# Pacing of the GpSimd indirect scatter of routed token rows to DRAM

A Trainium2 kernel in raw Bass, reviewed for correctness before it was run.

## The reference

~~~python
import numpy as np
import jax
import jax.numpy as jnp
def _softmax(x, axis=-1):
    return jax.nn.softmax(x, axis=axis)
def _gelu(x):
    return jax.nn.gelu(x, approximate=True)
def _silu(x):
    return jax.nn.silu(x)
def _sigmoid(x):
    return jax.nn.sigmoid(x)
def _layernorm(x, axis=-1, eps=1e-05):
    m = jnp.mean(x, axis=axis, keepdims=True)
    v = jnp.var(x, axis=axis, keepdims=True)
    return (x - m) / jnp.sqrt(v + eps)
def _scatter_add(tgt, idx, src, axis=0):
    return tgt.at[idx].add(src)
def _segment_sum(src, seg, n):
    return jax.ops.segment_sum(src, seg, n)
kernel_name = 'mk_sandwich_d1_jaxref_r8_e04fa8'
def setup_inputs(seed: int=0):
    np.random.seed(seed)
    _w = jnp.asarray
    def _L0_attn_setup():
        import jax, jax.numpy as jnp
        import numpy as np
        DIM = 256
        HIDDEN = 256
        HEADS = 4
        HD = HIDDEN // HEADS
        EPS = 1e-06
        BATCH = 4
        SEQ = 256
        key = jax.random.key(seed)
        k0, k1, k2, k3 = jax.random.split(key, 4)
        s = 0.02
        x = jax.random.normal(k0, (BATCH, SEQ, DIM), dtype=jnp.float32)
        W_in = jax.random.normal(k1, (HIDDEN, DIM), dtype=jnp.float32) * s
        W_gate = jax.random.normal(k2, (4 * HIDDEN, HIDDEN), dtype=jnp.float32) * s
        b_gate = jnp.zeros((4 * HIDDEN,), dtype=jnp.float32)
        rms_w = jnp.ones((HD,), dtype=jnp.float32)
        W_out = jax.random.normal(k3, (DIM, HIDDEN), dtype=jnp.float32) * s
        return {'x': x, 'W_in': W_in, 'W_gate': W_gate, 'b_gate': b_gate, 'rms_w': rms_w, 'W_out': W_out}
    _L0_attn_in = _L0_attn_setup()
    def _L0_ffn_setup():
        import jax, jax.numpy as jnp
        import numpy as np
        ALPHA = 1.702
        LIMIT = 7.0
        TOP_K = 4
        B, S, H = (1, 128, 256)
        E, D = (16, 256)
        key = jax.random.key(seed)
        ks = jax.random.split(key, 7)
        s = 0.02
        return {'hidden_states': jax.random.normal(ks[0], (B, S, H), dtype=jnp.float32), 'router_weight': jax.random.normal(ks[1], (E, H), dtype=jnp.float32) * s, 'router_bias': jax.random.normal(ks[2], (E,), dtype=jnp.float32) * s, 'gate_up_proj': jax.random.normal(ks[3], (E, H, 2 * D), dtype=jnp.float32) * s, 'gate_up_proj_bias': jax.random.normal(ks[4], (E, 2 * D), dtype=jnp.float32) * s, 'down_proj': jax.random.normal(ks[5], (E, D, H), dtype=jnp.float32) * s, 'down_proj_bias': jax.random.normal(ks[6], (E, H), dtype=jnp.float32) * s}
    _L0_ffn_in = _L0_ffn_setup()
    _d = {'L0_attn_x': _L0_attn_in['x'], 'L0_attn_W_in': _L0_attn_in['W_in'], 'L0_attn_W_gate': _L0_attn_in['W_gate'], 'L0_attn_b_gate': _L0_attn_in['b_gate'], 'L0_attn_rms_w': _L0_attn_in['rms_w'], 'L0_attn_W_out': _L0_attn_in['W_out'], 'L0_ffn_router_weight': _L0_ffn_in['router_weight'], 'L0_ffn_router_bias': _L0_ffn_in['router_bias'], 'L0_ffn_gate_up_proj': _L0_ffn_in['gate_up_proj'], 'L0_ffn_gate_up_proj_bias': _L0_ffn_in['gate_up_proj_bias'], 'L0_ffn_down_proj': _L0_ffn_in['down_proj'], 'L0_ffn_down_proj_bias': _L0_ffn_in['down_proj_bias']}
    _x0 = _d['L0_attn_x']
    _d['L0_attn_x'] = jax.random.normal(jax.random.fold_in(jax.random.key(seed), 1), (16, 256, 256), dtype=_x0.dtype)
    del _x0
    return _d
def reference(L0_attn_x, L0_attn_W_in, L0_attn_W_gate, L0_attn_b_gate, L0_attn_rms_w, L0_attn_W_out, L0_ffn_router_weight, L0_ffn_router_bias, L0_ffn_gate_up_proj, L0_ffn_gate_up_proj_bias, L0_ffn_down_proj, L0_ffn_down_proj_bias):
    def _L0_attn_ref(x, W_in, W_gate, b_gate, rms_w, W_out):
        import jax, jax.numpy as jnp
        import numpy as np
        DIM = 256
        HIDDEN = 256
        HEADS = 4
        HD = HIDDEN // HEADS
        EPS = 1e-06
        BATCH = 4
        SEQ = 256
        B, L, _ = x.shape
        xp = x @ W_in.T
        gates = xp @ W_gate.T + b_gate
        gates = gates.reshape(B, L, HEADS, 4 * HD).transpose(0, 2, 1, 3)
        i_g, f_g, o_g, c_t = jnp.split(gates, 4, axis=-1)
        i_g = jnp.exp(i_g)
        f_g = jax.nn.sigmoid(f_g)
        o_g = jax.nn.sigmoid(o_g)
        c_t = jnp.tanh(c_t)
        tm = lambda a: jnp.moveaxis(a, 2, 0)
        def step(c, g):
            i, f, o, cd = g
            c = f * c + i * cd
            c_norm = c * jax.lax.rsqrt(jnp.mean(c * c, axis=-1, keepdims=True) + EPS) * rms_w
            h = o * jnp.tanh(c_norm)
            return (c, h)
        c0 = jnp.zeros((B, HEADS, HD), dtype=x.dtype)
        _, hs = jax.lax.scan(step, c0, (tm(i_g), tm(f_g), tm(o_g), tm(c_t)))
        h_out = jnp.moveaxis(hs, 0, 1).reshape(B, L, HIDDEN)
        return h_out @ W_out.T
    def _L0_ffn_ref(hidden_states, router_weight, router_bias, gate_up_proj, gate_up_proj_bias, down_proj, down_proj_bias):
        import jax, jax.numpy as jnp
        import numpy as np
        ALPHA = 1.702
        LIMIT = 7.0
        TOP_K = 4
        B, S, H = (1, 128, 256)
        E, D = (16, 256)
        batch, seq, hdim = hidden_states.shape
        x = hidden_states.reshape(-1, hdim)
        T = x.shape[0]
        logits = x @ router_weight.T + router_bias
        top_val, top_idx = jax.lax.top_k(logits, TOP_K)
        top_val = jax.nn.softmax(top_val, axis=-1)
        router_scores = jnp.zeros_like(logits).at[jnp.arange(T)[:, None], top_idx].set(top_val)
        gate_up = jnp.einsum('th,ehd->etd', x, gate_up_proj) + gate_up_proj_bias[:, None, :]
        gate = gate_up[..., ::2]
        up = gate_up[..., 1::2]
        gate = jnp.minimum(gate, LIMIT)
        up = jnp.clip(up, -LIMIT, LIMIT)
        glu = gate * jax.nn.sigmoid(gate * ALPHA)
        out = jnp.einsum('etd,edh->eth', (up + 1.0) * glu, down_proj) + down_proj_bias[:, None, :]
        out = out * router_scores.T[:, :, None]
        out = out.sum(axis=0)
        return out.reshape(batch, seq, hdim)
    x = L0_attn_x
    x = x + _layernorm(_L0_attn_ref(_layernorm(x, axis=-1), L0_attn_W_in, L0_attn_W_gate, L0_attn_b_gate, L0_attn_rms_w, L0_attn_W_out), axis=-1)
    x = x + _layernorm(_L0_ffn_ref(_layernorm(x, axis=-1), L0_ffn_router_weight, L0_ffn_router_bias, L0_ffn_gate_up_proj, L0_ffn_gate_up_proj_bias, L0_ffn_down_proj, L0_ffn_down_proj_bias), axis=-1)
    return x
_drawn_inputs = setup_inputs
def setup_inputs(seed=0):
    import zlib
    import numpy as np
    out = dict(_drawn_inputs(seed))
    spreads = {'L0_attn_b_gate': (0.0, 0.1), 'L0_attn_rms_w': (1.0, 0.2)}
    factors = {}
    for name, (base, spread) in spreads.items():
        noise = np.random.default_rng([zlib.crc32(name.encode()), seed]).standard_normal(out[name].shape)
        drawn = base * np.exp(spread * noise) if base else spread * noise
        out[name] = jnp.asarray(drawn.astype(out[name].dtype))
    for name, factor in factors.items():
        out[name] = (out[name] * factor).astype(out[name].dtype)
    return out
~~~

## The kernel before

This version passed the check below.

Parts that the change does not touch are left out, as marked.

~~~python
import concourse.bass as bass
from concourse import mybir
from contextlib import ExitStack
import numpy as np
P = 128
BATCH, SEQ, DIM = 16, 256, 256
TOKENS = BATCH * SEQ
HEADS, HD = 4, 64
PAIRS = 2
KT = DIM // P
BLK = 512
BT = BLK // P
NBLK = TOKENS // BLK
NTILE = TOKENS // P
GATES = 4 * DIM
CHUNKS = GATES // P
E, TOPK, FF = 16, 4, 256
ROW = DIM + 2 * E
REGION = TOKENS + P
PAD0 = E * REGION
ZROWS = TOKENS * TOPK
TILES = -(-(ZROWS + E * (P - 1)) // P)
UN = 6
TURNS = -(-TILES // UN)
TILES = TURNS * UN
LIMIT, ALPHA = 7.0, 1.702
LN_EPS, RMS_EPS = 1e-5, 1e-6
MAGIC = float(0x5F3759DF)
ZIN = 8
PART = 1024
PARTS_GU, PARTS_DN = E * KT * 2 * FF // PART, E * KT * DIM // PART
PARTS = PARTS_GU + PARTS_DN
LATE = 6
AHEAD = 3
EARLY_SPLIT = 8
X_BITS, A_BITS = 11, 9
PER_TURN = 96
C_IDENT, C_HALF, C_IOTA, C_BASE, C_DEST, C_SEL = 0, 128, 130, 146, 162, 178
C_TILE = C_SEL + 8 * P
C_TRI16 = C_TILE + TILES
C_PAD = C_TRI16 + E
C_DUMP = C_PAD + ROW
C_LEN = C_DUMP + UN
B_TRI, B_ONE, B_PICK = 0, 128, 256
B_LEN = B_PICK + E * P
def constants():
    c = np.zeros((P, C_LEN), np.float32)
    p = np.arange(P)
    c[:, C_IDENT:C_IDENT + P] = np.eye(P)
    c[:, C_HALF:C_HALF + 2] = (p[:, None] // HD) == np.arange(2)
    c[:, C_IOTA:C_IOTA + E] = np.arange(E)
    c[:, C_BASE:C_BASE + E] = np.arange(E) * REGION
    c[:, C_DEST:C_DEST + BT * TOPK] = (TOPK * (P * np.arange(BT)[None, :, None] + p[:, None, None])
                                       + np.arange(TOPK)).reshape(P, -1)
    for j in range(BT):
        for q in range(PAIRS):
            for half in range(2):
                lo = C_SEL + (j * PAIRS + q) * P + half * HD
                c[j * HEADS + 2 * q + half, lo:lo + HD] = 1.0
    c[:, C_TILE:C_TILE + TILES] = np.arange(TILES)
    c[:E, C_TRI16:C_TRI16 + E] = np.arange(E)[:, None] <= np.arange(E)
    c[:, C_PAD + DIM:C_PAD + DIM + E] = 2 * ZROWS
    c[:, C_DUMP:C_DUMP + UN] = ZROWS + P * np.arange(UN) + p[:, None]
    b = np.zeros((P, B_LEN), np.float32)
    b[:, B_TRI:B_TRI + P] = p[:, None] < p
    b[:, B_ONE:B_ONE + P] = 1.0
    for e in range(E):
        for part in range(3):
            b[32 * part + e, B_PICK + e * P:B_PICK + (e + 1) * P] = 1.0
    return c, b
class Link:
    def __init__(self, eng, sem):
        self.eng, self.sem, self.n, self.turn = eng, sem, 0, 0
    def __call__(self, ins, apart=False):
        ins.then_inc(self.sem, 1)
        self.n += 1
        self.eng.wait_ge(self.sem, self.n + self.turn)
        if apart:
            self.eng.nop(nofuse=True)
    def send(self, ins):
        ins.then_inc(self.sem, 1)
        self.n += 1
        return self.n + self.turn
    def wait(self, count):
        self.eng.wait_ge(self.sem, count)
    def start(self, i, per):
        self.turn, self.per, self.first = i * per, per, self.n
    def stop(self, turns):
        assert self.n - self.first == self.per, (self.n - self.first, self.per)
        self.n, self.turn = self.first + self.per * turns, 0
def build(nc, x, w_in, w_gate, b_gate, rms_w, w_out, w_router, b_router, w_gu, b_gu, w_dn, b_dn,
          cst, cstb, out):
    f32, bf16, f16 = mybir.dt.float32, mybir.dt.bfloat16, mybir.dt.float16
    i32, u32 = mybir.dt.int32, mybir.dt.uint32
    ALU = mybir.AluOpType
    ACT = mybir.ActivationFunctionType
    AX = mybir.AxisListType.X
    ds = bass.ds
    ctx = ExitStack()
    with ctx:
        def sb(name, shape, dt=f32):
            return ctx.enter_context(nc.sbuf_tensor(name, shape, dt))
        def sem(name):
            return ctx.enter_context(nc.semaphore(name))
        routed = nc.dram_tensor("routed", [PAD0 + P, ROW], f32, kind="Internal").ap()
        expert_out = nc.dram_tensor("expert_out", [ZROWS + UN * P, DIM], f32, kind="Internal").ap()
        X = sb("X", [P, NTILE, DIM])
        W = sb("W", [P, (PARTS + AHEAD) * PART])
        K = sb("K", [P, C_LEN])
        KB = sb("KB", [P, B_LEN], bf16)
        Wd = sb("Wd", [P, NTILE, E])
        bias_gu = sb("bias_gu", [P, 2 * FF], bf16)
        Bdn = sb("Bdn", [E, DIM])
        tab_row = sb("tab_row", [1, TILES], i32)
        tab_e = sb("tab_e", [1, TILES], i32)
        tab_pad = sb("tab_pad", [1, E], i32)
        small = sb("small", [P, 1024])
        arena = sb("arena", [P, 11552])
        PS = ctx.enter_context(nc.psum_tensor("PS", [P, 8, 512], f32))
        W16 = W[:, :].bitcast(f16)
        KBf = W[:, 0:B_LEN]
        ident = K[:, C_IDENT:C_IDENT + P]
        triB, oneB = KB[:, B_TRI:B_TRI + P], KB[:, B_ONE:B_ONE + P]
        at = [0]
        def cut(n, parts=P):
            lo = at[0]
            at[0] += n
            assert at[0] <= 11552
            return arena[0:parts, lo:lo + n]
        WcT = cut(KT * GATES).rearrange("p (k g) -> p k g", k=KT)
        WoT = cut(PAIRS * DIM).rearrange("p (k g) -> p k g", k=PAIRS)
        WrT = cut(KT * E).rearrange("p (k g) -> p k g", k=KT)
        xn = cut(BT * DIM).rearrange("p (j d) -> p j d", j=BT)
        xT = cut(KT * BLK).rearrange("p (k t) -> p k t", k=KT)
        stage = at[0]
        g_o = [cut(PAIRS * BLK).rearrange("p (k t) -> p k t", k=PAIRS) for _ in range(2)]
        cell = [cut(PAIRS * BLK).rearrange("p (k t) -> p k t", k=PAIRS) for _ in range(2)]
        WgT = arena[:, stage:stage + KT * GATES].rearrange("p (k g) -> p k g", k=KT)
        WiT = arena[:, stage + KT * GATES:stage + KT * GATES + KT * DIM].rearrange("p (k g) -> p k g", k=KT)
        g_i, g_c, csq, g_f, cn, hT, yn, x2T = [
            W[:, n * PART:(n + 1) * PART].rearrange("p (k t) -> p k t", k=k)
            for n, k in zip((0, 1, *range(PARTS + AHEAD - LATE, PARTS + AHEAD)), (PAIRS,) * 6 + (BT, KT))]
        bias_src = arena[:, stage - KT * BLK - BT * DIM:stage - KT * BLK - BT * DIM + 2 * FF]
        spread = [arena[:, stage - KT * BLK - BT * DIM + 2 * FF + n * P:
                        stage - KT * BLK - BT * DIM + 2 * FF + (n + 1) * P] for n in range(2)]
        bias_rest = arena[:, stage + 2 * PART:stage + 3 * PART]
        junk = cut(PART // 2).bitcast(bf16)
        rows = [cut(BT * ROW).rearrange("p (j d) -> p j d", j=BT) for _ in range(2)]
        at[0] = 0
        xg = [cut(ROW) for _ in range(UN)]
        xh, xl, ah, al = [[cut(DIM // 2).bitcast(f16).rearrange("p (k t) -> p k t", k=KT) for _ in range(2)]
                          for _ in range(4)]
        gate = [cut(FF) for _ in range(2)]
        up = [cut(FF) for _ in range(2)]
        sg = [cut(FF) for _ in range(2)]
        glu = [cut(FF) for _ in range(2)]
        act_ = [cut(FF) for _ in range(2)]
        yb = [cut(DIM) for _ in range(UN)]
        dst = [cut(1).bitcast(u32) for _ in range(UN)]
        dstf = [cut(1) for _ in range(UN)]
        wgt = [cut(1) for _ in range(UN)]
        wraw = [cut(1) for _ in range(UN)]
        zz = [cut(2 * DIM).rearrange("p (u d) -> p u d", u=2) for _ in range(2)]
        sT = [cut(BT * P, E) for _ in range(2)]
        ws = [cut(BT * E).rearrange("p (j e) -> p j e", j=BT) for _ in range(2)]
        yz = [cut(BT * DIM).rearrange("p (j d) -> p j d", j=BT) for _ in range(2)]
        zin = [W[:, n * PART:(n + 1) * PART].rearrange("p (k d) -> p k d", k=TOPK) for n in range(ZIN)]
        zs = [W[:, n * PART:(n + 1) * PART].rearrange("p (u k d) -> p u k d", u=2, k=2)
              for n in range(ZIN, ZIN + ZIN // 2)]
        sat = [0]
        def tiny(n, dt=f32, parts=P):
            lo = sat[0]
            sat[0] += n
            assert sat[0] <= 1024
            v = small[0:parts, lo:lo + n]
            return v if dt == f32 else v.bitcast(dt)
        bG = tiny(CHUNKS)
        rmsw = tiny(1)
        bR = tiny(E)
        mv1 = tiny(NTILE * 2).rearrange("p (j s) -> p j s", s=2)
        r1 = tiny(NTILE)
        nv, na, nb_, ny = tiny(NTILE), tiny(NTILE), tiny(NTILE), tiny(NTILE)
        st2 = tiny(BT * 6).rearrange("p (j s) -> p j s", s=6)
        mv2 = tiny(BT * 2).rearrange("p (j s) -> p j s", s=2)
        mv3 = tiny(BT * 2).rearrange("p (j s) -> p j s", s=2)
        mr1 = tiny(NTILE)
        rs = tiny(BT + BT * HEADS)
        r2, mr2, mr3 = tiny(BT), tiny(BT), tiny(BT)
        rT = tiny(P, parts=BT * HEADS)
        top = tiny(BT * 8).rearrange("p (j s) -> p j s", s=8)
        topi = tiny(BT * 8, u32).rearrange("p (j s) -> p j s", s=8)
        logit = tiny(BT * E).rearrange("p (j s) -> p j s", s=E)
        topf = tiny(BT * TOPK).rearrange("p (j s) -> p j s", s=TOPK)
        wexp = tiny(BT * TOPK).rearrange("p (j s) -> p j s", s=TOPK)
        wsum = tiny(BT)
        dest = tiny(BT * TOPK).rearrange("p (j s) -> p j s", s=TOPK)
        slotf = tiny(BT * TOPK).rearrange("p (j s) -> p j s", s=TOPK)
        slot = [tiny(BT * TOPK, i32) for _ in range(2)]
        nt_col, dl_col, end_col = [tiny(1, parts=E) for _ in range(3)]
        cnt_i = tiny(1, i32, parts=E)
# ... lines 201 to 204 left out
        gu_hi, gu_lo = tiny(1), tiny(1)
        oh = sb("oh", [P, BT, TOPK, E])
        prod = sb("prod", [P, BT, TOPK, E])
        slot_e = sb("slot_e", [P, BT, E])
        chosen = sb("chosen", [P, BT, E], bf16)
# ... lines 210 to 220 left out
        xn_ready, xT_mm, xT_ready = sem("xn_ready"), sem("xT_mm"), sem("xT_ready")
        gate_mm, gate_act, f_ready = sem("gate_mm"), sem("gate_act"), sem("f_ready")
        u_ready = sem("u_ready")
        cell_ready, csq_ready, ms_mm = sem("cell_ready"), sem("csq_ready"), sem("ms_mm")
# ... lines 225 to 231 left out
        slot_ready = sem("slot_ready")
        rows_sent = [sem(f"rows_sent{b}") for b in range(2)]
        rows_free = sem("rows_free")
        v_link = sem("v_link")
# ... lines 236 to 297 left out
        def _(sp):
# ... lines 299 to 343 left out
            for b in range(2):
                sp.wait_ge(rows_sent[b], 16 * BT * TOPK * NBLK // 2)
            def load_tile(j, u):
                r = sp.value_load(tab_row[0:1, ds(j, 1)], min_val=0, max_val=PAD0)
# ... lines 348 to 355 left out
            for u in range(UN):
                sp.wait_ge(y_sent[u], 16 * TURNS)
            z_v = expert_out[0:ZROWS, :].rearrange("(n p k) d -> n p k d", p=P, k=TOPK)
            def load_z(n, u):
                sp.dma_start(zin[u], z_v[ds(n, 1), :, :, :].rearrange("n p k d -> (n p) k d")).then_inc(z_in[u], 16)
# ... lines 361 to 368 left out
        def _(pe):
# ... lines 370 to 383 left out
            def gates(t, c, first):
                if first or c >= 2:
                    pe.wait_ge(gate_act, 8 * t + (c - 1))
                for k in range(KT):
                    if c == 0:
# ... lines 389 to 434 left out
            def ranks(t):
                pe.wait_ge(chosen_ready, t + 1)
                pe.wait_ge(before_ready, t + 1)
                R = PS[:, 7, 256:256 + BT * E].rearrange("p (j e) -> p j e", e=E)
# ... lines 439 to 448 left out
            def step(s, s0, i=None):
                new, mid, old = on(s0, 0), on(s0, 1), on(s0, 2)
                for c in range(CHUNKS):
                    if c == CHUNKS - 1 and on(s0, -1):
                        transposes_x(s + 1)
                    if new:
# ... lines 455 to 459 left out
                    if c == 3 and s0 == NBLK:
                        pe.wait_ge(gate_act, 8 * NBLK)
                        peaks(0)
                    if c == 3 and mid:
# ... lines 464 to 563 left out
        def _(act):
# ... lines 565 to 574 left out
            def gate_chunk(t, c, s0):
# ... lines 576 to 583 left out
                nc.scalar.activation((g_c, g_i, g_f, g_o[s0 % 2])[kind][:, q, :], PS[:, 2 + c % 2, :],
                                     ACT.Exp if kind == 1 else ACT.Tanh, bias=bG[:, c:c + 1],
                                     scale=1.0 if kind < 2 else 0.5).then_inc(gate_act, 1)
                if c == 5:
                    act.wait_ge(gate_act, 8 * t + 6)
                    copy(g_f, g_f, bias=0.5, scale=0.5).then_inc(f_ready, 1)
            def norm_x(t):
# ... lines 591 to 600 left out
                                                X[:, ds(BT * t + j, 1), :].rearrange("p n d -> p (n d)"),
                                                ACT.Identity, bias=mr3[:, j:j + 1], scale=rs[:, j:j + 1])
                last.then_inc(x2_ready, 1)
            def square(t, par, later):
                act.wait_ge(cell_ready, t + 1)
                if later:
                    act.wait_ge(ms_mm, t)
                nc.scalar.activation(csq, cell[par], ACT.Square).then_inc(csq_ready, 1)
            def rms_row(t):
                act.wait_ge(rT_mm, t + 1)
                copy(rT, PS[0:BT * HEADS, 6, P:2 * P]).then_inc(rT_ready, 1)
            def tanh_c(t):
                act.wait_ge(cn_ready, t + 1)
                nc.scalar.activation(cn, cn, ACT.Tanh, scale=rmsw).then_inc(tanh_ready, 1)
            def norm_y(t):
                act.wait_ge(r2_ready, t + 1)
                for j in range(BT):
                    last = nc.scalar.activation(yn[:, j, :], PS[:, 4 + j // 2, (j % 2) * DIM:(j % 2 + 1) * DIM],
                                                ACT.Identity, bias=mr2[:, j:j + 1], scale=r2[:, j:j + 1])
                last.then_inc(yn_ready, 1)
            def evac_x2(t):
                for k in range(KT):
                    act.wait_ge(x2T_mm, 2 * t + (k + 1))
                    copy(x2T[:, k, :], PS[:, k, :]).then_inc(x2T_ready, 1)
            def weights_exp(t):
                act.wait_ge(wdiff, t + 1)
                nc.scalar.activation(wexp, wexp, ACT.Exp).then_inc(wexp_ready, 1)
            def squares(c):
                act.wait_ge(squared, c + 1)
                nc.scalar.activation(junk, source(c), ACT.Square, accum_out=ssq[:, ds(c, 1)]).then_inc(squared, 1)
            def high(c, down):
                act.wait_ge(low_done, c + 1)
                hi, lo = halves(c, down)
                nc.scalar.activation(hi, source(c).rearrange("p (e x) -> p e x", e=2 if down else 1), ACT.Copy,
                                     scale=w_scale[down]).then_inc(high_done, 1)
            def step(s, s0, i=None):
                new, mid, old = on(s0, 0), on(s0, 1), on(s0, 2)
                if s0 == NBLK + 1:
                    act.wait_ge(s_late, 16 * (LATE - 2) // 2)
                    for c in range(PARTS - LATE, PARTS - 2):
                        squares(c)
                for c in range(CHUNKS):
                    if c == 4 and old:
                        evac_x2(s - 2)
                    if c == 4 and mid:
                        tanh_c(s - 1)
                    if c == 0 and mid:
                        square(s - 1, (s0 - 1) % 2, s0 > 1)
                    if c == CHUNKS - 1 and s0 == NBLK:
                        act.wait_ge(scale_ready, 1)
                        for part in range(4):
                            high(part, 0)
                    if c == CHUNKS - 1 and mid:
                        norm_y(s - 1)
                    if c == CHUNKS - 1 and on(s0, -1):
                        act.wait_ge(gate_mm, 8 * s + 8)
                        evac_x(s + 1)
                    if new:
                        gate_chunk(s, c, s0)
                    if c == 1 and on(s0, -1):
                        if s0 < 2:
                            act.wait_ge(r1_ready, s0 + 2)
                        norm_x(s + 1)
                    if c == 3 and mid:
                        rms_row(s - 1)
                    if c == 3 and old:
                        norm_x1(s - 2, s0 % 2)
                    if c == 4 and s0 == NBLK + 1:
                        for part in (4, 5):
                            high(part, 0)
                    if c == 5 and old:
                        weights_exp(s - 2)
                    if c == 5 and s0 == NBLK + 1:
                        for part in range(6, EARLY_SPLIT):
                            high(part, 0)
                    if i is not None and c == 4:
                        if s0 == 3:
                            act.wait_ge(s_moe, 16 * (1 + (PARTS - LATE) // 2))
                        for n in range(4):
                            squares(4 * s + (n - 12))
                if s0 == NBLK - 1:
                    for c in range(PARTS_GU, PARTS - LATE):
                        squares(c)
            act.wait_ge(r1_ready, 1)
            norm_x(0)
            evac_x(0)
            act.wait_ge(half_b, 1)
            steps(act, step)
            act.wait_ge(s_last, 16)
            for c in range(PARTS - 2, PARTS):
                squares(c)
            with act.Fori(0, (PARTS_GU - EARLY_SPLIT) // 4) as i:
                for n in range(EARLY_SPLIT, EARLY_SPLIT + 4):
                    high(4 * i + n, 0)
            act.wait_ge(scale_ready, 2)
            with act.Fori(0, PARTS_DN // 4) as i:
                for n in range(PARTS_GU, PARTS_GU + 4):
                    high(4 * i + n, 1)
            def evac_tile(j, uj):
                act.wait_ge(tr_mm, j + 1)
                copy(xh[uj % 2], PS[:, uj % 2, 0:DIM].rearrange("p (k t) -> p k t", k=KT),
                     scale=float(2 ** X_BITS)).then_inc(xh_ready, 1)
            def tile_step(j, uj, i=None):
                running = i is not None
                if uj == 0:
                    evac_tile(0, 0)
                if running or j + 1 < TILES:
                    evac_tile(j + 1, uj + 1)
                if uj >= 1 and (running or j - 1 < TILES):
                    act.wait_ge(gate_ready, j)
                    nc.scalar.activation(sg[(uj + 1) % 2], gate[(uj + 1) % 2], ACT.Tanh, scale=ALPHA / 2).then_inc(sg_ready, 1)
                if uj >= 2 and (running or j - 2 < TILES):
                    act.wait_ge(aT_mm, j - 1)
                    copy(ah[uj % 2], PS[:, 4 + uj % 2, 0:FF].rearrange("p (k t) -> p k t", k=KT),
                         scale=act_scale).then_inc(ah_ready, 1)
                if uj >= 3:
                    u = (uj - 3) % UN
                    act.wait_ge(dst_ready, j - 2)
                    if uj - 3 >= UN:
                        turn = (uj - 3) // UN
                        act.wait_ge(y_sent[u], 16 * i + 16 * turn if running else 16 * turn)
                    act.wait_ge(y2_mm, j - 2)
                    copy(yb[u], PS[:, 6 + (uj + 1) % 2, 0:DIM], scale=wgt[u]).then_inc(y2_ready, 1)
            tiles(act, tile_step)
            def store(g):
                act.wait_ge(yo_ready, g + 1)
                act.dma_start(out_v[:, ds(BT * g, BT), :], X[:, ds(BT * g, BT), :]).then_inc(out_sent, 16)
            def stage_weights(g, b):
                copy(ws[b], Wd[:, ds(BT * g, BT), :]).then_inc(ws_ready, 1)
            def evac_weights(g, b):
                act.wait_ge(sT_mm, g + 1)
                copy(sT[b], PS[0:E, b, :]).then_inc(sT_ready, 1)
            for g in range(2):
                stage_weights(g, g)
            for g in range(NBLK + 2):
                b = g % 2
                if g < NBLK:
                    evac_weights(g, b)
                if g + 2 < NBLK:
                    stage_weights(g + 2, b)
                if g >= 2:
                    act.wait_ge(rz_ready, g - 1)
                    for u in range(BT):
                        last = nc.scalar.activation(
                            yz[b][:, u, :], PS[:, 2 + 2 * b + u // 2, (u % 2) * DIM:(u % 2 + 1) * DIM],
                            ACT.Identity, bias=mr2[:, u:u + 1], scale=r2[:, u:u + 1])
                    last.then_inc(yz_ready, 1)
                if g >= 3:
                    store(g - 3)
            store(NBLK - 1)
        @block.gpsimd
        def _(pool):
            def wait(s, n):
                pool.wait_ge(s, n)
                if not isinstance(n, int):
                    pool.nop(nofuse=True)
            def scatter(t):
                b = t % 2
                pool.wait_ge(slot_ready, t + 1)
                for jk in range(BT * TOPK):
                    if t + 4 < NBLK and jk % 3 == 0:
                        pool.wait_ge(gate_act, CHUNKS * (t + 3) + 5 + jk // 3)
                    idx = slot[b][:, jk:jk + 1].bitcast(u32)
                    pool.indirect_dma_start(routed, bass.IndirectOffsetOnAxis(ap=idx, axis=0),
                                            rows[b][:, jk // TOPK, :], None).then_inc(rows_sent[b], 16)
                pool.wait_ge(rows_sent[b], 16 * BT * TOPK * (t // 2 + 1))
                pool.sem_inc(rows_free, 1)
            for t in range(NBLK):
                scatter(t)
            pool.wait_ge(tab_ready, 1)
            def tile_step(j, uj, i, e, _):
                running = i is not None
                if uj >= 2 and (running or j - 2 < TILES):
                    u = (uj - 2) % UN
                    wait(y2_ready, j + 1)
                    pool.indirect_dma_start(expert_out, bass.IndirectOffsetOnAxis(ap=dst[u], axis=0),
                                            yb[u], None).then_inc(y_sent[u], 16)
                if running or j < TILES:
                    u = uj % UN
                    turn = uj // UN
                    if turn:
                        wait(y_sent[u], 16 * i + 16 * turn if running else 16 * turn)
                    wait(xg_in[u], 16 * i + (16 + 16 * turn) if running else 16 + 16 * turn)
                    pool.tensor_copy(wraw[u], xg[u][:, ds(e + (DIM + E), 1)])
                    pool.tensor_copy(dstf[u], xg[u][:, ds(e + DIM, 1)]).then_inc(dst_copied, 1)
                    wait(dst_copied, j + 1)
                    pool.tensor_scalar(wgt[u], wraw[u], y_inv, None, ALU.mult)
                    pool.tensor_scalar(dst[u], dstf[u], K[:, C_DUMP + u:C_DUMP + u + 1], None,
                                       ALU.min).then_inc(dst_ready, 1)
            pool.wait_ge(scale_ready, 2)
            pool.wait_ge(bias_done, 1)
            tiles(pool, tile_step, name=mybir.EngineType.Pool)
            def pair_sums(n, u, i):
                wait(z_in[u], 16 * i + 16)
                if u % 2 == 0:
                    wait(zz_free, (ZIN // 2) * i + (u // 2 + 1))
                pool.tensor_tensor(zs[u // 2][:, u % 2], zin[u][:, 0:2, :], zin[u][:, 2:4, :], ALU.add).then_inc(zs_ready, 1)
            with pool.Fori(0, NTILE // ZIN) as i:
                for u in range(ZIN):
                    pair_sums(ZIN * i + u, u, i)
        @block.vector
        def _(dve):
            v = nc.vector
            L = Link(dve, v_link)
            def newton(w, o, last=None):
                a, b, y, s = na[:, 0:w], nb_[:, 0:w], ny[:, 0:w], nv[:, 0:w]
                L(v.tensor_scalar(a.bitcast(i32), s.bitcast(i32), 1, None, ALU.logical_shift_right))
                L(v.tensor_scalar(y.bitcast(i32), a.bitcast(i32), -1.0, MAGIC, ALU.mult, ALU.add))
                for n in range(3):
                    L(v.tensor_tensor(a, y, y, ALU.mult))
                    L(v.scalar_tensor_tensor(b, a, -0.5, s, ALU.mult, ALU.mult))
                    (last if last and n == 2 else L)(
                        v.scalar_tensor_tensor(y if n < 2 else o, b, 1.5, y, ALU.add, ALU.mult))
            v.memset(before[:, :], 0.0).then_inc(before_ready, 1)
            def stats_x(place):
                for j in range(BT):
                    last = v.bn_stats(st2[:, j, :], X[:, ds(place + j, 1), :].rearrange("p n d -> p (n d)"))
                L(last, True)
                for j in range(BT):
                    last = v.bn_aggr(mv2[:, j, :], st2[:, j, :])
                L(last)
                L(v.tensor_copy(mv1[:, ds(place, BT), :], mv2))
            def norms_x(lo, hi):
                L(v.tensor_scalar(nv[:, 0:hi - lo], mv1[:, lo:hi, 1], LN_EPS, None, ALU.add))
                newton(hi - lo, r1[:, lo:hi])
                v.scalar_tensor_tensor(mr1[:, lo:hi], mv1[:, lo:hi, 0], -1.0, r1[:, lo:hi], ALU.mult,
                                       ALU.mult).then_inc(r1_ready, 1)
            dve.wait_ge(s_x[0], 16)
            stats_x(0)
            norms_x(0, BT)
            dve.wait_ge(s_w, 16 * 5)
            v.tensor_scalar(bG[:, 4:8], bG[:, 4:8], 0.5, None, ALU.mult).then_inc(half_b, 1)
            dve.wait_ge(s_const, 32)
            v.tensor_copy(KB[:, :], KBf).then_inc(kb_ready, 1)
            L(v.tensor_copy(dest, K[:, C_DEST:C_DEST + BT * TOPK].rearrange("p (j k) -> p j k", k=TOPK)))
            dve.wait_ge(s_x[1], 16)
            stats_x(BT)
            norms_x(BT, 2 * BT)
            with dve.Fori(1, NBLK // 2) as i:
                L.start(i - 1, 6)
                for b in range(2):
                    dve.wait_ge(s_x[b], 16 * i + 16)
                    dve.nop(nofuse=True)
                    stats_x(2 * BT * i + BT * b)
            L.stop(NBLK // 2 - 1)
            def scan(t, par):
                dve.wait_ge(gate_act, 8 * t + 4)
                L(v.tensor_tensor(g_i, g_i, g_c, ALU.mult))
                dve.sem_inc(u_ready, 1)
                dve.wait_ge(f_ready, t + 1)
                for q in range(PAIRS):
                    for b in range(BLK // SEQ):
                        w = slice(b * SEQ, (b + 1) * SEQ)
                        last = v.tensor_tensor_scan(cell[par][:, q, w], g_f[:, q, w], g_i[:, q, w], 0.0,
                                                    ALU.mult, ALU.add)
                last.then_inc(cell_ready, 1)
            def stats(src, mv, eps):
                dve.nop(nofuse=True)
                for j in range(BT):
                    last = v.bn_stats(st2[:, j, :], src(j))
                L(last, True)
                for j in range(BT):
                    last = v.bn_aggr(mv[:, j, :], st2[:, j, :])
                L(last)
                L(v.tensor_scalar(nv[:, 0:BT], mv[:, :, 1], eps, None, ALU.add))
            def residual(t):
                Xb = X[:, ds(BT * t, BT), :]
                dve.wait_ge(yn_ready, t + 1)
                L(v.tensor_tensor(Xb, Xb, yn, ALU.add))
                stats(lambda j: X[:, ds(BT * t + j, 1), :].rearrange("p n d -> p (n d)"), mv3, LN_EPS)
            def block_norms(t, mid, old):
                if not old:
                    L(v.memset(nv[:, 0:BT], 1.0))
                if mid:
                    dve.wait_ge(ms_mm, t + 1)
                    L(v.tensor_scalar(nv[:, BT:BT + BT * HEADS], PS[:, 6, 0:BT * HEADS], 1.0 / HD, RMS_EPS,
                                      ALU.mult, ALU.add))
                    def done(ins):
                        ins.then_inc(rms_ready, 1)
                        dve.wait_ge(rms_ready, t + 1)
                    newton(BT + BT * HEADS, rs, done)
                else:
                    newton(BT, rs[:, 0:BT])
                if old:
                    v.scalar_tensor_tensor(mr3, mv3[:, :, 0], -1.0, rs[:, 0:BT], ALU.mult, ALU.mult).then_inc(r3_ready, 1)
            def y_stats(t):
                dve.wait_ge(y_mm, t + 1)
                stats(lambda j: PS[:, 4 + j // 2, (j % 2) * DIM:(j % 2 + 1) * DIM], mv2, 4 * LN_EPS)
            def y_norm(done=r2_ready):
                a, b, y, x = na[:, 0:BT], nb_[:, 0:BT], ny[:, 0:BT], nv[:, 0:BT]
                n = L.send(v.tensor_scalar(a.bitcast(i32), x.bitcast(i32), 1, None, ALU.logical_shift_right))
                yield
                L.wait(n)
                n = L.send(v.tensor_scalar(y.bitcast(i32), a.bitcast(i32), -1.0, MAGIC, ALU.mult, ALU.add))
                for turn in range(3):
                    yield
                    L.wait(n)
                    n = L.send(v.tensor_tensor(a, y, y, ALU.mult))
                    yield
                    L.wait(n)
                    n = L.send(v.scalar_tensor_tensor(b, a, -0.5, x, ALU.mult, ALU.mult))
                    yield
                    L.wait(n)
                    n = L.send(v.scalar_tensor_tensor(r2 if turn == 2 else y, b, 1.5, y, ALU.add, ALU.mult))
                yield
                L.wait(n)
                v.scalar_tensor_tensor(mr2, mv2[:, :, 0], -1.0, r2, ALU.mult, ALU.mult).then_inc(done, 1)
            def scale_cell(t, par):
                dve.wait_ge(rb_mm, t + 1)
                v.tensor_tensor(cn, cell[par], PS[:, 4:6, :], ALU.mult).then_inc(cn_ready, 1)
            def hidden(t, par):
                dve.wait_ge(tanh_ready, t + 1)
                v.scalar_tensor_tensor(hT, g_o[par], 1.0, cn, ALU.add, ALU.mult).then_inc(h_ready, 1)
            JK = [P, BT, TOPK, E]
            def choose(t, par):
                dve.wait_ge(log_mm, t + 1)
                L(v.tensor_tensor(logit, PS[:, 7, 0:BT * E].rearrange("p (j e) -> p j e", e=E),
                                  bR.unsqueeze(1).to_broadcast([P, BT, E]), ALU.add), True)
                for j in range(BT):
                    last = v.max(top[:, j, :], logit[:, j, :])
                L(last, True)
                for j in range(BT):
                    last = v.max_index(topi[:, j, :], top[:, j, :], logit[:, j, :])
                L(last)
                v.tensor_tensor(wexp, top[:, :, 0:TOPK], top[:, :, 0:1].to_broadcast([P, BT, TOPK]),
                                ALU.subtract).then_inc(wdiff, 1)
                L(v.tensor_copy(topf, topi[:, :, 0:TOPK]))
                L(v.tensor_tensor(oh[:, :, :, :], K[:, C_IOTA:C_IOTA + E].unsqueeze(1).unsqueeze(1).to_broadcast(JK),
                                  topf.unsqueeze(3).to_broadcast(JK), ALU.is_equal))
# ... lines 930 to 932 left out
            def row_tails(t, par):
# ... lines 934 to 947 left out
                L.wait(m)
                L.send(v.tensor_scalar(dest, dest, float(TOPK * BLK), None, ALU.add))
                n = L.send(v.tensor_tensor(wexp, wexp, wsum.unsqueeze(2).to_broadcast([P, BT, TOPK]), ALU.mult))
                yield
                L.wait(n)
# ... lines 953 to 961 left out
            def slots(t, par):
# ... lines 963 to 967 left out
                L(v.tensor_reduce(slotf, prod[:, :, :, :], AX, ALU.add))
                v.tensor_copy(slot[par].rearrange("p (j k) -> p j k", k=TOPK), slotf).then_inc(slot_ready, 1)
                L(v.tensor_reduce(mstep[:, :], chosen[:, :, :].rearrange("p j e -> p e j"), AX, ALU.add))
                v.tensor_tensor(before[:, :], before[:, :], mstep[:, :], ALU.add).then_inc(before_ready, 1)
# ... lines 972 to 1143 left out
def kernel(**inputs):
# ... lines 1145 to 1150 left out
    wg = a["L0_attn_W_gate"].reshape(PAIRS, 2, 4, HD, DIM)[:, :, order].transpose(2, 0, 1, 3, 4).reshape(GATES, DIM)
    bg = a["L0_attn_b_gate"].reshape(PAIRS, 2, 4, HD)[:, :, order].transpose(2, 0, 1, 3).reshape(CHUNKS, P)
    gu = a["L0_ffn_gate_up_proj"].reshape(E, KT, P, FF, 2).transpose(2, 0, 1, 4, 3)
    dn = a["L0_ffn_down_proj"].reshape(E, KT, P, DIM).transpose(2, 0, 1, 3)
    cst, cstb = constants()
    arrays = {
# ... lines 1157 to 1160 left out
        "rms_w": np.ascontiguousarray(np.tile(a["L0_attn_rms_w"], 2).reshape(P, 1)),
# ... lines 1162 to 1173 left out
    args = [nc.dram_tensor(n, v.shape, f32, kind="ExternalInput").ap() for n, v in arrays.items()]
    out = nc.dram_tensor("out", [TOKENS, DIM], f32, kind="ExternalOutput").ap()
# ... lines 1176 to 1179 left out
~~~

## The change

The scatter phase sends each block's 512 tokens, with four expert choices each, to the `routed` buffer as 16 indirect DMAs issued from GpSimd. The earlier version spread the issue of these DMAs over the gate activations of a later block. This version throttles the scatter on its own progress: before DMA `jk` it waits until all but the most recent `IN_FLIGHT - 1` issued DMAs of the block are counted complete. At most two scatters are then outstanding, whatever the pace of the other engines.

~~~diff
--- before.py
+++ after.py
@@ -26,8 +26,9 @@
 LIMIT, ALPHA = 7.0, 1.702
 LN_EPS, RMS_EPS = 1e-5, 1e-6
 MAGIC = float(0x5F3759DF)
 ZIN = 8
+IN_FLIGHT = 2
 PART = 1024
 PARTS_GU, PARTS_DN = E * KT * 2 * FF // PART, E * KT * DIM // PART
 PARTS = PARTS_GU + PARTS_DN
 LATE = 6
@@ -757,10 +758,10 @@
             def scatter(t):
                 b = t % 2
                 pool.wait_ge(slot_ready, t + 1)
                 for jk in range(BT * TOPK):
-                    if t + 4 < NBLK and jk % 3 == 0:
-                        pool.wait_ge(gate_act, CHUNKS * (t + 3) + 5 + jk // 3)
+                    if jk >= IN_FLIGHT:
+                        pool.wait_ge(rows_sent[b], 16 * (BT * TOPK * (t // 2) + jk - IN_FLIGHT + 1))
                     idx = slot[b][:, jk:jk + 1].bitcast(u32)
                     pool.indirect_dma_start(routed, bass.IndirectOffsetOnAxis(ap=idx, axis=0),
                                             rows[b][:, jk // TOPK, :], None).then_inc(rows_sent[b], 16)
                 pool.wait_ge(rows_sent[b], 16 * BT * TOPK * (t // 2 + 1))
~~~

## The check

The check is the build for the chip, then a run in the instruction-level simulator with its race detector on. The run must end, and the outputs must be finite and agree with the reference within bounds. The ways it can end:

A. it passes
B. a data race: two accesses to the same memory (SBUF, PSUM or DRAM) that nothing orders, a PSUM bank conflict among them
C. a semaphore race: a wait that different increments can meet, or an increment or clear that is not ordered with a wait and can change what the wait sees
D. deadlock or hang: instructions wait on each other for ever, whether the build finds the cycle, the simulator stops, or the run times out
E. NaN or inf turns up in an output or on the way
F. wrong values: finite, but they differ from the reference by more than the check allows
G. a read of memory that was never written or still holds another tile's data, or an access out of bounds
H. the build refuses the kernel: no space, an operand or instruction that the hardware rules do not allow, or a check of the builder such as low-precision accumulation
I. the chip stops the program with an error

## The review, before the run

**What changed.** Only `scatter(t)` on GpSimd changes. NBLK = 8 and BT·TOPK = 16, so each block issues 16 indirect DMAs on `rows_sent[t % 2]`, each adding 16.

**Count and liveness: safe.** For t = 0 and jk = 2, the wait is 16·(0 + 2 − 2 + 1) = 16, with two DMAs (32 increments) already issued. For jk = 15 it is 16·14 = 224, with 240 issued. For t = 2 the base is 256, which the closing wait of t = 0 has already reached. The largest total is 16·16·4 = 1024, matching SP's `16 * BT * TOPK * NBLK // 2`. No wait asks for more than has been issued, so there is no hang.

**Loss of the `gate_act` wait: appears safe.** It applied only when `t + 4 < NBLK`, so blocks 4 to 7 already ran without it. The data dependence is carried by `pool.wait_ge(slot_ready, t + 1)`, which stays. The old wait looks like pacing only.

**Source buffers: safe.** `rows[b]` and `slot[b]` are released through `rows_free`. Pool increments that only after the closing wait for all 16 DMAs of the block: `16 * BT * TOPK * (t // 2 + 1)`. An early pass of an intermediate wait cannot release a buffer.

**Destination: safe.** Different tokens and ranks give different rows of `routed`. SP waits for both full totals before the expert phase loads from `routed`. Shapes, dtypes, index views and numerics are untouched.

**Doubtful place: the meaning of the new wait.** `pool.wait_ge(rows_sent[b], 16 * (BT * TOPK * (t // 2) + jk - IN_FLIGHT + 1))` is an intermediate wait on a semaphore with two DMAs in flight.

- At t = 0, jk = 2, DMAs 0 and 1 are outstanding and each will add 16 to `rows_sent[0]`.
- The threshold of 16 can be met by DMA 0 alone, by DMA 1 alone, or by a mix such as 9 + 7.
- At jk = 3 the threshold is 32 while up to three DMAs can be unfinished, because the previous wait identified no particular DMA.
- The pattern repeats for jk = 2..15 in all eight blocks, giving 112 such waits.

Issue order on one GpSimd queue does not settle it. The Trainium skill's page "DMA: Bandwidth & Descriptors" says that a DMA's 16 increments come from engines that finish independently. It also says that two in-flight DMAs on one semaphore can fill each other's count, and it advises one semaphore per in-flight slot.

The kernel follows that discipline in other places. It has one `y_sent[u]` and one `z_in[u]` per slot. The late weight parts have their own `s_late` and `s_last` instead of a running threshold on one semaphore. Before the change, `rows_sent[b]` was waited on only at full block totals, where every issued increment is required and the set is unique.

As a throttle the ambiguity is harmless to the data, because no access relies on the intermediate wait. A detector that asks which increments satisfy a wait would still reject it, and this would be the first fault reported. The version passes only if the detector treats one queue's completions as ordered, or ignores waits that guard no access. Alternating two semaphores by `jk % 2`, each with at most one DMA outstanding, would keep the depth of two without ambiguity.

The least trusted line is the new `pool.wait_ge(rows_sent[b], ...)` inside the `jk` loop.

Chances: A 0.20, B 0.03, C 0.72, D 0.02, E 0.00, F 0.01, G 0.01, H 0.01, I 0.00.

Forecast: C.

## The result

The version failed with a semaphore race.

~~~text
SemaphoreRace: Pool (I-4228) waits for semaphore $153 rows_sent0 >= 16, which can be met by Pool (I-4222) (incremented it to 16) and also by Pool (I-4225) (incremented it to 32): on hardware the wait may pass after either.
~~~

## The repair

A later version passed the same check. Against the failing version:

~~~diff
--- before.py
+++ after.py
@@ -21,19 +21,18 @@
 ZROWS = TOKENS * TOPK
 TILES = -(-(ZROWS + E * (P - 1)) // P)
 UN = 6
 TURNS = -(-TILES // UN)
 TILES = TURNS * UN
 LIMIT, ALPHA = 7.0, 1.702
 LN_EPS, RMS_EPS = 1e-5, 1e-6
 MAGIC = float(0x5F3759DF)
 ZIN = 8
-IN_FLIGHT = 2
 PART = 1024
 PARTS_GU, PARTS_DN = E * KT * 2 * FF // PART, E * KT * DIM // PART
 PARTS = PARTS_GU + PARTS_DN
 LATE = 6
 AHEAD = 3
 EARLY_SPLIT = 8
 X_BITS, A_BITS = 11, 9
 PER_TURN = 96
 C_IDENT, C_HALF, C_IOTA, C_BASE, C_DEST, C_SEL = 0, 128, 130, 146, 162, 178
@@ -751,26 +750,29 @@
             store(NBLK - 1)
         @block.gpsimd
         def _(pool):
             def wait(s, n):
                 pool.wait_ge(s, n)
                 if not isinstance(n, int):
                     pool.nop(nofuse=True)
             def scatter(t):
                 b = t % 2
+                per = BT * TOPK // 2
                 pool.wait_ge(slot_ready, t + 1)
                 for jk in range(BT * TOPK):
-                    if jk >= IN_FLIGHT:
-                        pool.wait_ge(rows_sent[b], 16 * (BT * TOPK * (t // 2) + jk - IN_FLIGHT + 1))
+                    lane = jk % 2
+                    if t or jk >= 2:
+                        pool.wait_ge(rows_sent[lane], 16 * (per * t + jk // 2))
                     idx = slot[b][:, jk:jk + 1].bitcast(u32)
                     pool.indirect_dma_start(routed, bass.IndirectOffsetOnAxis(ap=idx, axis=0),
-                                            rows[b][:, jk // TOPK, :], None).then_inc(rows_sent[b], 16)
-                pool.wait_ge(rows_sent[b], 16 * BT * TOPK * (t // 2 + 1))
+                                            rows[b][:, jk // TOPK, :], None).then_inc(rows_sent[lane], 16)
+                for lane in range(2):
+                    pool.wait_ge(rows_sent[lane], 16 * per * (t + 1))
                 pool.sem_inc(rows_free, 1)
             for t in range(NBLK):
                 scatter(t)
             pool.wait_ge(tab_ready, 1)
             def tile_step(j, uj, i, e, _):
                 running = i is not None
                 if uj >= 2 and (running or j - 2 < TILES):
                     u = (uj - 2) % UN
                     wait(y2_ready, j + 1)
~~~

## Which parts matter

Each of these was run through the same check:

- only the part of the repair at lines 760 to 767 (from `pool.wait_ge(slot_ready, t + 1)`) of the failing version: passed the check

## Why

**The fault.** The line is `pool.wait_ge(rows_sent[b], 16 * (BT * TOPK * (t // 2) + jk - IN_FLIGHT + 1))`. All 16 indirect DMAs of a block add 16 to the same semaphore, `rows_sent[b]`. With `IN_FLIGHT = 2`, DMA `jk` waits for one DMA's worth less than the block has issued so far. Such a total does not say which DMA is still missing.

**How the message comes about.** On `rows_sent[0]` the threshold 16 arises once: at t = 0, jk = 2 it is 16·(16·0 + 2 − 2 + 1) = 16. The other waits on that semaphore ask for more. Before jk = 2 the loop has issued exactly two DMAs on it, jk = 0 and jk = 1, with no wait between them. These are therefore the two increments in the message, I-4222 and I-4225, and the waiter I-4228 is the throttle before the third DMA.

In the simulator's order they bring the count to 16 and then to 32. Nothing orders their completions, so either can bring the semaphore to 16, and the checker reports exactly that. By the same arithmetic all 14 throttle waits of each block, 112 in all, have this shape. The tool names only the first.

The closing wait `16 * BT * TOPK * (t // 2 + 1)` is free of this. It asks for every increment issued on `rows_sent[b]` so far, so only one set of DMAs meets it.

**What the repair does.** It chooses the semaphore by `lane = jk % 2` instead of by block parity, and waits for `16 * (per * t + jk // 2)` with `per` = 8. When DMA `jk` is about to issue, its lane has had exactly 8t + jk // 2 DMAs issued, and the wait asks for all of them. At t = 0, jk = 2, lane 0 has had only DMA 0, so the threshold 16 has one source.

Each lane then has at most one DMA outstanding, and the two lanes together at most two. This cures the ambiguity and does not merely silence the check: the depth of two now holds by count. In the failing version the total could also be made up of partial increments from several DMAs, so the depth was not held to two.

**The accompanying lines.** The closing waits must change with the lanes. Block 0 now adds only 128 to each lane, so the old closing wait of 256 on `rows_sent[0]` could not be met (by count; that mixture was not run). The new pair waits for `16 * per * (t + 1)` on both lanes, which still holds back `rows_free` until the whole block has landed.

SP's unchanged wait for `16 * BT * TOPK * NBLK // 2` = 1024 on each semaphore stays right, since each lane gets 16·8·8 = 1024. For t ≥ 1 the waits at jk = 0 and 1 ask for 128·t, which the previous block's closing waits have already reached, so they add nothing.

**What has nothing to do with it.** The rewrite of `scatter` alone passed, so deleting `IN_FLIGHT` is only tidying. The repair does not bring back the old `gate_act` wait and passes, so dropping that wait was not the fault under this check.

**Not settled.** The pieces inside the scatter rewrite were not run apart. Whether a depth of one with the old semaphores would also pass was not run. No run shows whether either form of throttle helps speed.

## On a chip

By the code, probably no wrong data: only the issue of the next scatter relies on the ambiguous waits, while `rows_free` and SP's loads rely on full totals. The looseness itself is real, because the Trainium skill's page "DMA: Bandwidth & Descriptors" says that two DMAs in flight on one semaphore can fill each other's count, so more than two scatters could be unfinished at once. Nothing shown tells whether that greater depth does any harm.

## The review in hindsight

The review forecast C and was right. The deciding step was to put numbers into the new wait at t = 0, jk = 2 and ask which increments could meet it: "The threshold of 16 can be met by DMA 0 alone, by DMA 1 alone, or by a mix such as 9 + 7." That is the pair of increments the tool reported, at the first place it could appear.

Comparing with the earlier version, where `rows_sent[b]` "was waited on only at full block totals", showed why the old code passed with the same two semaphores. The review also separated the safe data path from the ambiguous throttle, so harmless data did not lead it to forecast a pass.

Its suggestion of alternating two semaphores by `jk % 2` is the form the passing repair took. No real flaw shows.

## What to carry to other kernels

When a change adds a wait on a DMA semaphore below the total issued so far, list every DMA in flight on that semaphore and ask which of them could bring it to the threshold. If more than one can, the checker can report a semaphore race, as here, even where no buffer depends on the wait. For a window of N DMAs, use N semaphores in rotation and, before issuing the next DMA on one, wait on it for everything issued on it. Then recount the closing waits and the waits on other engines, since the totals per semaphore may have changed.
